# Start-up fills on the Pool engine and their semaphore waits in the fused grouped-conv and NVFP4 feed-forward kernel

A Trainium2 kernel in raw Bass, reviewed for correctness before it was run.

## The reference

~~~python
import numpy as np
import jax
import jax.numpy as jnp
def _softmax(x, axis=-1):
    return jax.nn.softmax(x, axis=axis)
def _gelu(x):
    return jax.nn.gelu(x, approximate=True)
def _silu(x):
    return jax.nn.silu(x)
def _sigmoid(x):
    return jax.nn.sigmoid(x)
def _layernorm(x, axis=-1, eps=1e-05):
    m = jnp.mean(x, axis=axis, keepdims=True)
    v = jnp.var(x, axis=axis, keepdims=True)
    return (x - m) / jnp.sqrt(v + eps)
def _scatter_add(tgt, idx, src, axis=0):
    return tgt.at[idx].add(src)
def _segment_sum(src, seg, n):
    return jax.ops.segment_sum(src, seg, n)
kernel_name = 'mk_adaln_ffn_d1_seqx_r4_01771c'
def setup_inputs(seed: int=0):
    np.random.seed(seed)
    _w = jnp.asarray
    def _rec_inputs():
        import jax
        import jax.numpy as jnp
        _rk = jax.random.key(seed)
        x = -0.000125 + 0.9999 * jax.random.normal(jax.random.fold_in(_rk, 1), (32, 64, 1024), jnp.float32)
        _lenS = 64 - jax.random.randint(jax.random.fold_in(_rk, 7), (32,), 0, max(1, 64 // 4) + 1, jnp.int32)
        _lenS2 = 64 - jax.random.randint(jax.random.fold_in(_rk, 8), (32,), 0, max(1, 64 // 4) + 1, jnp.int32)
        cond_128 = 0.0061147 + 1.02565 * jax.random.normal(jax.random.fold_in(_rk, 11), (32, 128), jnp.float32)
        fside_S_0 = -0.022604 + 0.987366 * jax.random.normal(jax.random.fold_in(_rk, 12), (64,), jnp.float32)
        return (x, cond_128, fside_S_0)
    x, cond_128, fside_S_0 = _rec_inputs()
    def _L0_cond_setup():
        import jax, jax.numpy as jnp
        import numpy as np
        from jax import lax
        N, C_IN, L = (32, 64, 1024)
        C_OUT, K, GROUPS = (64, 9, 4)
        C_DIM, PAD, STRIDE = (128, 4, 1)
        key = jax.random.key(seed)
        k1, k2, k3, k4, k5 = jax.random.split(key, 5)
        x = jax.random.normal(k1, (N, C_IN, L), dtype=jnp.float32)
        c = jax.random.normal(k2, (N, C_DIM), dtype=jnp.float32)
        weight = jax.random.normal(k3, (C_OUT, C_IN // GROUPS, K), dtype=jnp.float32)
        c_weight = jax.random.normal(k4, (C_OUT, C_DIM), dtype=jnp.float32)
        bias = jax.random.normal(k5, (C_OUT,), dtype=jnp.float32)
        return {'x': x, 'c': c, 'weight': weight, 'c_weight': c_weight, 'bias': bias}
    _L0_cond_all = _L0_cond_setup()
    _L0_cond_in = {k: v for k, v in _L0_cond_all.items() if k in ('weight', 'c_weight')}
    del _L0_cond_all
    def _L0_ffn_setup():
        import jax, jax.numpy as jnp
        import numpy as np
        F8_MAX = 448.0
        F4_MAX = 6.0
        BLOCK = 16
        _LEVELS = jnp.array([0.0, 0.5, 1.0, 1.5, 2.0, 3.0, 4.0, 6.0], dtype=jnp.float32)
        _MIDS = (_LEVELS[:-1] + _LEVELS[1:]) * 0.5
        def _e2m1_round(a):
            s = jnp.sign(a)
            m = jnp.clip(jnp.abs(a), 0.0, F4_MAX)
            idx = jnp.searchsorted(_MIDS, m, side='left')
            return s * jnp.take(_LEVELS, idx)
        def _e4m3(x):
            return jnp.clip(x, -F8_MAX, F8_MAX).astype(jnp.float8_e4m3fn).astype(jnp.float32)
        def nvfp4_fake_quant(x, s2):
            shp = x.shape
            K = shp[-1]
            xb = x.reshape(shp[:-1] + (K // BLOCK, BLOCK))
            amax = jnp.max(jnp.abs(xb), axis=-1, keepdims=True)
            sf = _e4m3(amax * s2 / F4_MAX)
            scale = sf / s2
            safe = jnp.where(scale > 0.0, scale, 1.0)
            q = _e2m1_round(xb / safe)
            deq = jnp.where(scale > 0.0, q * scale, 0.0)
            return deq.reshape(shp)
        key = jax.random.key(seed)
        kx, kw, kb, ks = jax.random.split(key, 4)
        K, N = (1024, 1024)
        x = jax.random.normal(kx, (4, 512, K), dtype=jnp.float32)
        weight = jax.random.uniform(kw, (N, K), dtype=jnp.float32)
        bias = jax.random.uniform(kb, (N,), dtype=jnp.float32)
        dummy = jax.random.uniform(ks, (1, K), dtype=jnp.float32)
        s_in2 = (F8_MAX * F4_MAX / jnp.max(jnp.abs(dummy))).reshape(1)
        return {'x': x, 'weight': weight, 'bias': bias, 's_in2': s_in2}
    _L0_ffn_all = _L0_ffn_setup()
    _L0_ffn_in = {k: v for k, v in _L0_ffn_all.items() if k in ('weight', 'bias', 's_in2')}
    del _L0_ffn_all
    return {'x': x, 'cond_128': cond_128, 'fside_S_0': fside_S_0, 'L0_cond_weight': _L0_cond_in['weight'], 'L0_cond_c_weight': _L0_cond_in['c_weight'], 'L0_ffn_weight': _L0_ffn_in['weight'], 'L0_ffn_bias': _L0_ffn_in['bias'], 'L0_ffn_s_in2': _L0_ffn_in['s_in2']}
def reference(x, cond_128, fside_S_0, L0_cond_weight, L0_cond_c_weight, L0_ffn_weight, L0_ffn_bias, L0_ffn_s_in2):
    import jax
    import jax.numpy as jnp
    def _L0_cond_ref(x, c, weight, c_weight, bias):
        import jax, jax.numpy as jnp
        import numpy as np
        from jax import lax
        N, C_IN, L = (32, 64, 1024)
        C_OUT, K, GROUPS = (64, 9, 4)
        C_DIM, PAD, STRIDE = (128, 4, 1)
        out = lax.conv_general_dilated(x, weight, window_strides=(STRIDE,), padding=[(PAD, PAD)], dimension_numbers=('NCH', 'OIH', 'NCH'), feature_group_count=GROUPS)
        ctx = jnp.einsum('nd,od->no', c, c_weight)
        out = out + ctx[:, :, None] + bias[None, :, None]
        return out
    def _L0_ffn_ref(x, weight, bias, s_in2):
        import jax, jax.numpy as jnp
        import numpy as np
        F8_MAX = 448.0
        F4_MAX = 6.0
        BLOCK = 16
        _LEVELS = jnp.array([0.0, 0.5, 1.0, 1.5, 2.0, 3.0, 4.0, 6.0], dtype=jnp.float32)
        _MIDS = (_LEVELS[:-1] + _LEVELS[1:]) * 0.5
        def _e2m1_round(a):
            s = jnp.sign(a)
            m = jnp.clip(jnp.abs(a), 0.0, F4_MAX)
            idx = jnp.searchsorted(_MIDS, m, side='left')
            return s * jnp.take(_LEVELS, idx)
        def _e4m3(x):
            return jnp.clip(x, -F8_MAX, F8_MAX).astype(jnp.float8_e4m3fn).astype(jnp.float32)
        def nvfp4_fake_quant(x, s2):
            shp = x.shape
            K = shp[-1]
            xb = x.reshape(shp[:-1] + (K // BLOCK, BLOCK))
            amax = jnp.max(jnp.abs(xb), axis=-1, keepdims=True)
            sf = _e4m3(amax * s2 / F4_MAX)
            scale = sf / s2
            safe = jnp.where(scale > 0.0, scale, 1.0)
            q = _e2m1_round(xb / safe)
            deq = jnp.where(scale > 0.0, q * scale, 0.0)
            return deq.reshape(shp)
        s2_in = s_in2.reshape(())
        s2_w = F8_MAX * F4_MAX / jnp.max(jnp.abs(weight))
        x_dq = nvfp4_fake_quant(x, s2_in)
        w_dq = nvfp4_fake_quant(weight, s2_w)
        return jnp.einsum('bsk,nk->bsn', x_dq, w_dq) + bias
    x = x + _L0_ffn_ref(_L0_cond_ref(x, cond_128, L0_cond_weight, L0_cond_c_weight, fside_S_0), L0_ffn_weight, L0_ffn_bias, L0_ffn_s_in2)
    return x
_drawn_inputs = setup_inputs
def setup_inputs(seed=0):
    import zlib
    import numpy as np
    out = dict(_drawn_inputs(seed))
    spreads = {}
    factors = {'L0_ffn_bias': 55.043}
    for name, (base, spread) in spreads.items():
        noise = np.random.default_rng([zlib.crc32(name.encode()), seed]).standard_normal(out[name].shape)
        drawn = base * np.exp(spread * noise) if base else spread * noise
        out[name] = jnp.asarray(drawn.astype(out[name].dtype))
    for name, factor in factors.items():
        out[name] = (out[name] * factor).astype(out[name].dtype)
    return out
~~~

## The kernel before

This version failed with a data race:

~~~text
RaceCondition: Serialization hazard (Pool instruction with Q7 core 6 writing SBUF partitions 96-111 then Pool instruction with Q7 core 0 writing SBUF partitions 96-111): the earlier instruction is Pool instruction #8 and engine Pool is only synchronized with Pool instructions through #4 when the current instruction issues; two Q7 cores both reading, or both writing, the same 16 SBUF partitions at the same time can corrupt data and hang the Pool engine (seen on trn2 hardware). Make the Pool engine wait for the earlier instruction's completion before it issues the current one.
Earlier instruction:
I-251 :  PL Memset out=[dt.float32@ones_set:[[32, 128], [1, 32]]] mode=Const constant=1065353216  update:S[made]++1
Current instruction:
I-253 :  PL Memset out=[dt.float32@xin0_set+405764:[[4224, 32], [264, 16], [1, 4]]] mode=Const constant=0  update:S[made]++1
~~~

~~~python
from contextlib import ExitStack
import concourse.bass as bass
from concourse import mybir
ALU = mybir.AluOpType
ACT = mybir.ActivationFunctionType
AXX = mybir.AxisListType.X
F32 = mybir.dt.float32
BF16 = mybir.dt.bfloat16
U32 = mybir.dt.uint32
U16 = mybir.dt.uint16
P = 128
BANK = 512
F8_MAX = 448.0
F4_MAX = 6.0
QB = 16
F8_TINY = 2.0 ** -9
F8_NORMAL = 2.0 ** -6
ROUND_F8 = 1.5 * 2.0 ** 20
ROUND_F4 = 63.0
TIES_DOWN = 1.0 + 2.0 ** -21
def adaln_ffn(nc: bass.Bass, x, cond, fside, cw, ccw, w, wbias, s_in2, out):
    B, S, L = x.shape
    CO, CG, KT = cw.shape
    D = cond.shape[1]
    N = w.shape[0]
    G = S // CG
    PAD = KT // 2
    R = 8
    NK = P // B
    LK = L // NK
    HALO = LK + 2 * PAD
    NWIN = LK // R + 1
    PAIRS = 2 * G
    LP = LK // 2
    COLS = LP * CG
    NB = LP // QB
    SC = NB * CG
    HALF = COLS // 2
    BLK = R * CG
    PERBANK = BANK // BLK
    NT = N // P
    KTILES = L // P
    WS = NT * L // QB
    AT = CG // NK
    XT_STEPS = (NWIN + PERBANK - 1) // PERBANK
    RES = NT
    WU = NT // 2
    assert B * NK == P and CG * R == P and LP == P and CO == S and BLK == P and N == L
    with ExitStack() as ctx:
        def sb(name, shape, dt):
            return ctx.enter_context(nc.sbuf_tensor(name, shape, dt))
        def pb(name, shape, dt):
            return ctx.enter_context(nc.psum_tensor(name, shape, dt))
        def sem(name):
            return ctx.enter_context(nc.semaphore(name))
        ident = sb("ident", [P, P], F32)
        ident16 = sb("ident16", [P, P], BF16)
        ones = sb("ones", [P, B], F32)
        cond_in = sb("cond_in", [B, D], F32)
        ccw_in = sb("ccw_in", [CO, D], F32)
        fside_in = sb("fside_in", [1, CO], F32)
        cw_pad = sb("cw_pad", [CO, CG, KT + 2 * R], F32)
        cw_win = sb("cw_win", [CO, 2 * R, CG, R], F32)
        cond_t = sb("cond_t", [D, B], F32)
        ccw_t = sb("ccw_t", [D, CO], F32)
        offs = sb("offs", [B, 3, CO], F32)
        offs16 = sb("offs16", [3 * B, CO], BF16)
        offs_hi = sb("offs_hi", [B, 2, CO], BF16)
        spread = sb("spread", [3 * B, NK, B], BF16)
        toep = sb("toep", [P, G, 2, R, CG], F32)
        s2x = sb("s2x", [P, 1], F32)
        s2w = sb("s2w", [P, 1], F32)
        per6 = sb("per6", [P, 2], F32)
        rec_s2 = sb("rec_s2", [P, 2], F32)
        rec_up = sb("rec_up", [P, 2], F32)
        undo = sb("undo", [P, 1], F32)
        peak1 = sb("peak1", [P, 1], F32)
        peak_all = sb("peak_all", [P, 1], F32)
        rec_peak = sb("rec_peak", [P, 1], F32)
        bias_b = sb("bias_b", [P, N], F32)
        xin = [sb(f"xin{i}", [P, CG, HALO], F32) for i in range(2)]
        xwin = sb("xwin", [P, NWIN, CG, R], F32)
        xcol = sb("xcol", [P, NWIN, P], F32)
        w_in = sb("w_in", [P, NT, L], F32)
        peaks_x = [sb(f"peaks_x{i}", [P, SC], F32) for i in range(2)]
        peaks_w = sb("peaks_w", [P, WS], F32)
        sv = sb("sv", [P, WS], F32)
        se = sb("se", [P, WS], F32)
        sk = sb("sk", [P, WS], F32)
        st, sm = sv, se
        sf_x = [sb(f"sf_x{i}", [P, SC], BF16) for i in range(2)]
        inv_x = sb("inv_x", [P, SC], F32)
        sf_w = sb("sf_w", [P, WS], BF16)
        inv_w = sb("inv_w", [P, WS], F32)
        scaled = [sb(f"scaled{i}", [P, COLS], F32) for i in range(2)]
        q_top = sb("q_top", [P, COLS], BF16)
        q_lim = sb("q_lim", [P, COLS], BF16)
        q_add = sb("q_add", [P, COLS], BF16)
        q_sum = q_top
        q_val = sb("q_val", [P, COLS], BF16)
        coded = [sb(f"coded{i}", [P, COLS], BF16) for i in range(2)]
        xq_t = [sb(f"xq_t{i}", [P, 2, NK, CG, B], BF16) for i in range(2)]
        wq_t = sb("wq_t", [P, KTILES, N], BF16)
        rows = [w_in[:, i, :] for i in range(RES)]
        zsum = pb("zsum", [P, 4, BANK], F32)
        turn = [pb(f"turn{i}", [P, BANK], F32) for i in range(2)]
        ffn = [pb(f"ffn{i}", [P, BANK], F32) for i in range(2)]
        made = sem("made")
        small_in = sem("small_in")
        taps_in = sem("taps_in")
        xin_in = [sem(f"xin_in{i}") for i in range(2)]
        w_landed = [sem(f"w_landed{i}") for i in range(NT)]
        rows_in = [sem(f"rows_in{i}") for i in range(RES)]
        rows_out = [sem(f"rows_out{i}") for i in range(RES)]
        taps_cut = sem("taps_cut")
        turned = sem("turned")
        cleared = sem("cleared")
        windows_cut = sem("windows_cut")
        offs_step = sem("offs_step")
        offs_set = sem("offs_set")
        conv_done = sem("conv_done")
        ffn_done = sem("ffn_done")
        x_peak = sem("x_peak")
        w_peak = sem("w_peak")
        w_peak1 = sem("w_peak1")
        w_peak_all = sem("w_peak_all")
        consts = sem("consts")
        scale_step = sem("scale_step")
        was_scaled = sem("was_scaled")
        round_step = sem("round_step")
        x_coded = sem("x_coded")
        w_coded = sem("w_coded")
        biased = sem("biased")
        finished = sem("finished")
        x_tok = x.rearrange("b (g a q) l -> g a q b l", g=G, q=NK)
        out_tok = out.rearrange("b (g a q) l -> g a q b l", g=G, q=NK)
        hi = [scaled[i][:, :].bitcast(U16).rearrange("p (n two) -> p n two", two=2)[:, :, 1] for i in range(2)]
        def xstep(g):
            return XORDER[("x", g)]
        def qstep(i):
            return XORDER[("q", i)]
        order = [("x", 0)] + [("q", 0)] + [("w", j) for j in range(NT)] + [("x", 1)]
        for i in range(2, PAIRS + 1):
            if i % 2 and i // 2 + 1 < G:
                order.append(("x", i // 2 + 1))
            order.append(("q", i - 1))
        XORDER, at = {}, 4
        for kind, n in order:
            XORDER[(kind, n)] = at
            at += {"x": XT_STEPS, "q": 2, "w": 1}[kind]
        def unit_of_x(i):
            return i if i == 0 else i + WU
        def conv_free(i, c):
            return 2 * unit_of_x(i - 1) + c + 1
        block = ctx.enter_context(nc.Block())
        @block.sync
        def _(sp):
            sp.dma_start(cond_in[:], cond).then_inc(small_in, 16)
            sp.dma_start(ccw_in[:], ccw).then_inc(small_in, 16)
            sp.dma_start(fside_in[:], fside.rearrange("(a n) -> a n", a=1)).then_inc(small_in, 16)
            sp.dma_start(s2x[:], s_in2.rearrange("(a n) -> a n", a=1).broadcast_to([P, 1])).then_inc(small_in, 16)
            sp.wait_ge(made, 3)
            sp.dma_start(cw_pad[:, :, R:R + KT], cw).then_inc(taps_in, 16)
            def load_group(g):
                if g >= 2:
                    sp.wait_ge(windows_cut, 3 * (g - 1))
                for k in range(NK):
                    lo, hi_ = max(0, k * LK - PAD), min(L, (k + 1) * LK + PAD)
                    at = lo - (k * LK - PAD)
                    sp.dma_start(xin[g % 2][k * B:(k + 1) * B, :, at:at + hi_ - lo],
                                 x[:, g * CG:(g + 1) * CG, lo:hi_]).then_inc(xin_in[g % 2], 16)
            def load_rows(n):
                if n >= RES:
                    sp.wait_ge(rows_out[n % RES], 16 * NK * (n // RES))
                for q in range(NK):
                    sp.dma_start(rows[n % RES][q * B:(q + 1) * B, :],
                                 x_tok[n // AT, n % AT, q]).then_inc(rows_in[n % RES], 16)
            load_group(0)
            for j in range(NT):
                sp.dma_start(w_in[:, j, :], w[j * P:(j + 1) * P, :]).then_inc(w_landed[j], 16)
            sp.dma_start(bias_b[:], wbias.rearrange("(a n) -> a n", a=1).broadcast_to([P, N])).then_inc(small_in, 16)
            load_group(1)
            sp.wait_ge(was_scaled, 2 * (WU + 1))
            for n in range(RES):
                load_rows(n)
            for n in range(G * AT):
                if n % AT == 0 and 2 <= n // AT + 2 < G:
                    load_group(n // AT + 2)
                sp.wait_ge(finished, 2 * (n + 1))
                for q in range(NK):
                    sp.dma_start(out_tok[n // AT, n % AT, q],
                                 rows[n % RES][q * B:(q + 1) * B, :]).then_inc(rows_out[n % RES], 16)
                if n + RES < G * AT:
                    load_rows(n + RES)
            for i in range(RES):
                sp.wait_ge(rows_out[i], 16 * NK * (G * AT // RES))
        @block.gpsimd
        def _(pool):
            nc.gpsimd.memset(ident[:], 1.0).then_inc(made, 1)
            nc.gpsimd.memset(ident16[:], 1.0).then_inc(made, 1)
            nc.gpsimd.memset(cw_pad[:], 0.0).then_inc(made, 1)
            nc.gpsimd.memset(ones[:], 1.0).then_inc(made, 1)
            for i in range(2):
                nc.gpsimd.memset(xin[i][0:B, :, 0:PAD], 0.0).then_inc(made, 1)
                nc.gpsimd.memset(xin[i][P - B:P, :, HALO - PAD:HALO], 0.0).then_inc(made, 1)
            pool.wait_ge(made, 8)
            for m in (ident, ident16):
                nc.gpsimd.affine_select(out=m[:], in_=m[:], compare_op=ALU.is_equal, fill=0.0, base=0,
                                        pattern=[[-1, P]], channel_multiplier=1).then_inc(made, 1)
            pool.wait_ge(w_peak1, 1)
            nc.gpsimd.partition_all_reduce(peak_all[:], peak1[:], P, bass.bass_isa.ReduceOp.max).then_inc(w_peak_all, 1)
            pool.wait_ge(small_in, 16 * 5)
            for n in range(G * AT):
                pool.wait_ge(rows_in[n % RES], 16 * NK * (n // RES + 1))
                nc.gpsimd.tensor_tensor(rows[n % RES], rows[n % RES], bias_b[:], ALU.add).then_inc(biased, 1)
        @block.tensor
        def _(pe):
            step = [0]
            def turn_bank():
                n = step[0]
                step[0] += 1
                if n >= 2:
                    pe.wait_ge(cleared, n - 1)
                return turn[n % 2]
            def windows(g):
                for s in range(XT_STEPS):
                    t = turn_bank()
                    for i, v in enumerate(range(s * PERBANK, min(NWIN, (s + 1) * PERBANK))):
                        if v % 11 == 0:
                            pe.wait_ge(windows_cut, 3 * g + v // 11 + 1)
                        last = nc.tensor.transpose(t[:, i * P:(i + 1) * P],
                                                   xwin[:, v].rearrange("p c r -> p (c r)"), ident[:])
                    last.then_inc(turned, 1)
            def convolve(i, c):
                g, h = i // 2, i % 2
                if 2 * i + c >= 2:
                    pe.wait_ge(was_scaled, conv_free(i, c))
                for bb in range(2):
                    z = zsum[:, 2 * c + bb, :]
                    b0 = PERBANK * (4 * h + 2 * c + bb)
                    nc.tensor.matmul(z, spread[:].rearrange("p k b -> p (k b)"),
                                     offs16[:, None, g * CG:(g + 1) * CG].broadcast_to([3 * B, BANK // CG, CG]),
                                     start=True, stop=False)
                    pe.wait_ge(cleared, xstep(g) + min(b0 // PERBANK + 2, XT_STEPS))
                    tp = toep[:, g].rearrange("p s r o -> p (s r o)")
                    nc.tensor.matmul(z[:, 0:BLK], xcol[:, b0, :], tp[:, BLK:], start=False, stop=False)
                    for t in range(1, PERBANK):
                        nc.tensor.matmul(z[:, (t - 1) * BLK:(t + 1) * BLK], xcol[:, b0 + t, :], tp,
                                         start=False, stop=False)
                    last = nc.tensor.matmul(z[:, BANK - BLK:], xcol[:, b0 + PERBANK, :], tp[:, :BLK],
                                            start=False, stop=True)
                last.then_inc(conv_done, 1)
            def turn_codes(i):
                pe.wait_ge(x_coded, i + 1)
                v = coded[unit_of_x(i) % 2][:].rearrange("p (l o) -> p l o", o=CG)
                for o8 in range(2):
                    t = turn_bank()[:].bitcast(BF16)
                    for o in range(CG // 2):
                        last = nc.tensor.transpose(t[:, o * P:(o + 1) * P], v[:, :, o8 * (CG // 2) + o], ident16[:])
                    last.then_inc(turned, 1)
            def turn_weight(j):
                pe.wait_ge(w_coded, j // 2 + 1)
                t = turn_bank()[:].bitcast(BF16)
                cd = coded[(1 + j // 2) % 2]
                for kt in range(KTILES):
                    c0 = (j % 2) * L + kt * P
                    last = nc.tensor.transpose(t[:, kt * P:(kt + 1) * P], cd[:, c0:c0 + P], ident16[:])
                last.then_inc(turned, 1)
            def project(u):
                g, a, nh = u // (2 * AT), u // 2 % AT, u % 2
                if u >= 2:
                    pe.wait_ge(finished, u - 1)
                pe.wait_ge(cleared, qstep(2 * g + 1) + 2)
                for kt in range(KTILES):
                    lhs = xq_t[g % 2][:, kt % 2, kt // 2, a * NK:(a + 1) * NK, :].rearrange("p o b -> p (o b)")
                    last = nc.tensor.matmul(ffn[nh][:], lhs, wq_t[:, kt, nh * BANK:(nh + 1) * BANK],
                                            start=kt == 0, stop=kt == KTILES - 1)
                last.then_inc(ffn_done, 1)
            pe.wait_ge(made, 10)
            pe.wait_ge(small_in, 64)
            t = turn_bank()
            nc.tensor.transpose(t[:, 0:B], cond_in[:], ident[0:B, 0:B])
            nc.tensor.transpose(t[:, B:B + CO], ccw_in[:], ident[0:CO, 0:CO]).then_inc(turned, 1)
            pe.wait_ge(taps_cut, 2 * R)
            for part in range(2):
                t = turn_bank()
                for r in range(R):
                    u = (part + 1) * R - r - 1
                    last = nc.tensor.transpose(t[:, r * CO:(r + 1) * CO], cw_win[:, u].rearrange("p c r -> p (c r)"),
                                               ident[0:CO, 0:CO])
                last.then_inc(turned, 1)
            t = turn_bank()
            nc.tensor.matmul(t[0:B, 0:CO], cond_t[:], ccw_t[:], start=True, stop=False)
            nc.tensor.matmul(t[0:B, 0:CO], ones[0:1, 0:B], fside_in[:], start=False, stop=True).then_inc(turned, 1)
            windows(0)
            pe.wait_ge(offs_set, 6)
            for i in range(2):
                for c in range(2):
                    convolve(i, c)
                if i == 1:
                    turn_codes(0)
            for j in range(NT):
                turn_weight(j)
            windows(1)
            unit = 0
            for i in range(2, PAIRS + 3):
                if i < PAIRS:
                    convolve(i, 0)
                n = 4 if i >= 3 else 0
                for _ in range(n // 2):
                    project(unit)
                    unit += 1
                if i < PAIRS:
                    convolve(i, 1)
                if i % 2 and i // 2 + 1 < G:
                    windows(i // 2 + 1)
                for _ in range(n // 2):
                    project(unit)
                    unit += 1
                if i <= PAIRS:
                    turn_codes(i - 1)
        @block.scalar
        def _(act):
            step = [0]
            def next_bank():
                n = step[0]
                step[0] += 1
                act.wait_ge(turned, n + 1)
                return turn[n % 2]
            def cut_windows(g):
                act.wait_ge(xin_in[g % 2], 16 * NK * (g // 2 + 1))
                if g >= 1:
                    act.wait_ge(turned, xstep(g - 1) + XT_STEPS)
                for s in range(3):
                    src = xin[g % 2][:, :, R * 11 * s:R * 11 * (s + 1)].rearrange("p c (t r) -> p t c r", r=R)
                    nc.scalar.copy(xwin[:, 11 * s:11 * (s + 1)], src).then_inc(windows_cut, 1)
            def copy_windows(g):
                if g >= 1:
                    act.wait_ge(conv_done, 4 * g)
                for s in range(XT_STEPS):
                    n = min(NWIN, (s + 1) * PERBANK) - s * PERBANK
                    t = next_bank()
                    nc.scalar.copy(xcol[:, s * PERBANK:s * PERBANK + n, :],
                                   t[:, 0:n * P].rearrange("p (t m) -> p t m", m=P)).then_inc(cleared, 1)
            def copy_codes(i):
                g, h = i // 2, i % 2
                if g >= 2 and h == 0:
                    act.wait_ge(ffn_done, 2 * AT * (g - 1))
                for o8 in range(2):
                    t = next_bank()[:].bitcast(BF16).rearrange("p (o k b) -> p o k b", k=NK, b=B)
                    dst = xq_t[g % 2][:, h, :, o8 * (CG // 2):(o8 + 1) * (CG // 2), :]
                    nc.scalar.copy(dst.rearrange("p k o b -> p o k b"), t).then_inc(cleared, 1)
            def copy_weight(j):
                t = next_bank()[:].bitcast(BF16).rearrange("p (k n) -> p k n", n=P)
                nc.scalar.copy(wq_t[:, :, j * P:(j + 1) * P], t).then_inc(cleared, 1)
            act.wait_ge(taps_in, 16)
            for u in range(2 * R):
                nc.scalar.copy(cw_win[:, u], cw_pad[:, :, u + 1:u + 1 + R]).then_inc(taps_cut, 1)
            t = next_bank()
            nc.scalar.copy(cond_t[:], t[:, 0:B])
            nc.scalar.copy(ccw_t[:], t[:, B:B + CO]).then_inc(cleared, 1)
            for part in range(2):
                t = next_bank()
                dst = toep[:, :, 1 - part].rearrange("p g r o -> p r g o")
                nc.scalar.copy(dst, t[:].rearrange("p (r g o) -> p r g o", r=R, g=G)).then_inc(cleared, 1)
            t = next_bank()
            nc.scalar.copy(offs[:, 0], t[0:B, 0:CO]).then_inc(cleared, 1)
            for s in range(3):
                blk = slice(s * B, (s + 1) * B)
                nc.scalar.copy(spread[blk], ident16[blk, None, blk].broadcast_to([B, NK, B])).then_inc(offs_set, 1)
            cut_windows(0)
            act.wait_ge(offs_step, 4)
            nc.scalar.copy(offs16[0:B], offs_hi[:, 0]).then_inc(offs_set, 1)
            nc.scalar.copy(offs16[B:2 * B], offs_hi[:, 1]).then_inc(offs_set, 1)
            nc.scalar.copy(offs16[2 * B:], offs[:, 2]).then_inc(offs_set, 1)
            copy_windows(0)
            cut_windows(1)
            copy_codes(0)
            for j in range(NT):
                copy_weight(j)
            copy_windows(1)
            for i in range(2, PAIRS + 1):
                if i % 2 and i // 2 + 1 < G:
                    cut_windows(i // 2 + 1)
                    copy_windows(i // 2 + 1)
                copy_codes(i - 1)
        @block.vector
        def _(dve):
            steps = {"scale": 0, "round": 0, "half": 0}
            def scale_step_of(k, peaks, n, which, sf, inv):
                s0 = steps["scale"]
                if k:
                    dve.wait_ge(scale_step, s0)
                steps["scale"] += 1
                if k == 0:
                    ins = nc.vector.tensor_scalar(sv[:, :n], peaks, per6[:, which:which + 1], F8_MAX, ALU.mult, ALU.min)
                elif k == 1:
                    ins = nc.vector.tensor_scalar(se[:, :n].bitcast(U32), sv[:, :n].bitcast(U32), 0x7F800000, None,
                                                  ALU.bitwise_and)
                elif k == 2:
                    ins = nc.vector.tensor_scalar(sk[:, :n], se[:, :n], F8_NORMAL, ROUND_F8, ALU.max, ALU.mult)
                elif k == 3:
                    ins = nc.vector.tensor_tensor(st[:, :n], sv[:, :n], sk[:, :n], ALU.add)
                elif k == 4:
                    ins = nc.vector.tensor_tensor(sf, st[:, :n], sk[:, :n], ALU.subtract)
                elif k == 5:
                    ins = nc.vector.tensor_scalar(sm[:, :n], sf, F8_TINY, rec_up[:, which:which + 1], ALU.max, ALU.mult)
                else:
                    ins = nc.vector.reciprocal(inv, sm[:, :n])
                ins.then_inc(scale_step, 1)
            def round_step_of(k, n, sf_view, done):
                r0 = steps["round"]
                if k == 0:
                    dve.wait_ge(was_scaled, 2 * (n + 1))
                else:
                    dve.wait_ge(round_step, r0)
                steps["round"] += 2 if k == 2 else k < 5
                if k == 0:
                    nc.vector.tensor_scalar(q_top[:].bitcast(U16), hi[n % 2], 1, None,
                                            ALU.bitwise_or).then_inc(round_step, 1)
                elif k == 1:
                    nc.vector.tensor_scalar(q_lim[:], q_top[:], F4_MAX, -F4_MAX, ALU.min, ALU.max).then_inc(round_step, 1)
                elif k == 2:
                    nc.vector.tensor_scalar(q_add[:].bitcast(U16), q_lim[:].bitcast(U16), 0x7FFF, None,
                                            ALU.bitwise_and).then_inc(round_step, 1)
                    dve.wait_ge(round_step, r0 + 1)
                    nc.vector.tensor_scalar(q_add[:], q_add[:], 1.5, ROUND_F4, ALU.max,
                                            ALU.mult).then_inc(round_step, 1)
                elif k == 3:
                    nc.vector.tensor_tensor(q_sum[:], q_lim[:], q_add[:], ALU.add).then_inc(round_step, 1)
                elif k == 4:
                    nc.vector.tensor_tensor(q_val[:], q_sum[:], q_add[:], ALU.subtract).then_inc(round_step, 1)
                else:
                    dst, src, sf = sf_view
                    nc.vector.tensor_tensor(dst, src, sf, ALU.mult).then_inc(done, 1)
            def x_view(i):
                n = unit_of_x(i)
                v = lambda t: t[:].rearrange("p (l s) -> p l s", s=SC)
                return v(coded[n % 2]), v(q_val), sf_x[i % 2][:, None, :].broadcast_to([P, QB, SC])
            def w_view(m):
                nb = P // QB
                v = lambda t: t[:].rearrange("p (k l s) -> p k l s", l=QB, s=nb)
                sf = sf_w[:, m * SC:(m + 1) * SC].rearrange("p (k s) -> p k s", s=nb)
                return v(coded[(1 + m) % 2]), v(q_val), sf[:, :, None, :].broadcast_to([P, 2 * KTILES, QB, nb])
            def coded_free(n):
                if n < 2:
                    return
                m = n - 2
                if m == 0 or m > WU:
                    dve.wait_ge(turned, qstep(0 if m == 0 else m - WU) + 2)
                else:
                    dve.wait_ge(turned, XORDER[("w", 2 * m - 1)] + 1)
            def peak_x(i, c):
                dve.wait_ge(conv_done, 2 * i + c + 1)
                z = zsum[:, 2 * c:2 * c + 2, :].rearrange("p z n -> p (z n)")
                nc.vector.tensor_reduce(peaks_x[i % 2][:, c * SC // 2:(c + 1) * SC // 2].rearrange("p (t o) -> p t o", o=CG),
                                        z.rearrange("p (t l o) -> p t o l", l=QB, o=CG), AXX, ALU.max,
                                        apply_absolute_value=True).then_inc(x_peak, 1)
            def divide_x(i, c):
                n = unit_of_x(i)
                z = zsum[:, 2 * c:2 * c + 2, :].rearrange("p z n -> p (z n)").rearrange("p (t l o) -> p t l o", l=QB, o=CG)
                d = scaled[n % 2][:].rearrange("p (l t o) -> p t l o", t=NB, o=CG)[:, c * NB // 2:(c + 1) * NB // 2]
                v = inv_x[:, c * SC // 2:(c + 1) * SC // 2].rearrange("p (t o) -> p t o", o=CG)
                nc.vector.tensor_tensor(d, z, v[:, :, None, :].broadcast_to([P, NB // 2, QB, CG]),
                                        ALU.mult).then_inc(was_scaled, 1)
            def divide_w(m, j):
                n, nb = 1 + m, P // QB
                src = w_in[:, 2 * m + j, :].rearrange("p (s l) -> p s l", l=QB)
                d = scaled[n % 2][:, j * L:(j + 1) * L].rearrange("p (k l s) -> p k s l", l=QB, s=nb)
                v = inv_w[:, (2 * m + j) * (L // QB):(2 * m + j + 1) * (L // QB)]
                nc.vector.tensor_tensor(d, src.rearrange("p (k s) l -> p k s l", s=nb),
                                        v.rearrange("p (k s) -> p k s", s=nb)[:, :, :, None].broadcast_to([P, KTILES, nb, QB]),
                                        ALU.mult).then_inc(was_scaled, 1)
            def finish(u):
                n, nh = u // 2, u % 2
                dve.wait_ge(ffn_done, u + 1)
                if nh == 0:
                    dve.wait_ge(biased, n + 1)
                r = rows[n % RES][:, nh * BANK:(nh + 1) * BANK]
                nc.vector.scalar_tensor_tensor(r, ffn[nh][:], undo[:], r, ALU.mult, ALU.add).then_inc(finished, 1)
            dve.wait_ge(cleared, 4)
            nc.vector.tensor_copy(offs_hi[:, 0], offs[:, 0]).then_inc(offs_step, 1)
            dve.wait_ge(offs_step, 1)
            nc.vector.tensor_tensor(offs[:, 1], offs[:, 0], offs_hi[:, 0], ALU.subtract).then_inc(offs_step, 1)
            dve.wait_ge(offs_step, 2)
            nc.vector.tensor_copy(offs_hi[:, 1], offs[:, 1]).then_inc(offs_step, 1)
            dve.wait_ge(offs_step, 3)
            nc.vector.tensor_tensor(offs[:, 2], offs[:, 1], offs_hi[:, 1], ALU.subtract).then_inc(offs_step, 1)
            nc.vector.tensor_scalar(per6[:, 0:1], s2x[:], 1.0 / F4_MAX, None, ALU.mult).then_inc(consts, 1)
            nc.vector.reciprocal(rec_s2[:, 0:1], s2x[:]).then_inc(consts, 1)
            dve.wait_ge(consts, 2)
            nc.vector.tensor_scalar(rec_up[:, 0:1], rec_s2[:, 0:1], TIES_DOWN, None, ALU.mult).then_inc(consts, 1)
            for j in range(NT):
                dve.wait_ge(w_landed[j], 16)
                nc.vector.tensor_reduce(peaks_w[:, j * (L // QB):(j + 1) * (L // QB)],
                                        w_in[:, j, :].rearrange("p (s l) -> p s l", l=QB), AXX, ALU.max,
                                        apply_absolute_value=True).then_inc(w_peak, 1)
            dve.wait_ge(w_peak, NT)
            nc.vector.tensor_reduce(peak1[:], peaks_w[:], AXX, ALU.max).then_inc(w_peak1, 1)
            dve.wait_ge(consts, 3)
            for c in range(2):
                peak_x(0, c)
            dve.wait_ge(x_peak, 2)
            for k in range(7):
                scale_step_of(k, peaks_x[0][:], SC, 0, sf_x[0][:], inv_x[:])
            dve.wait_ge(scale_step, 7)
            for c in range(2):
                divide_x(0, c)
            dve.wait_ge(w_peak_all, 1)
            nc.vector.reciprocal(rec_peak[:], peak_all[:]).then_inc(consts, 1)
            dve.wait_ge(consts, 4)
            nc.vector.tensor_scalar(s2w[:], rec_peak[:], F8_MAX * F4_MAX, None, ALU.mult).then_inc(consts, 1)
            dve.wait_ge(consts, 5)
            nc.vector.tensor_scalar(per6[:, 1:2], s2w[:], 1.0 / F4_MAX, None, ALU.mult).then_inc(consts, 1)
            nc.vector.reciprocal(rec_s2[:, 1:2], s2w[:]).then_inc(consts, 1)
            dve.wait_ge(consts, 7)
            nc.vector.tensor_scalar(rec_up[:, 1:2], rec_s2[:, 1:2], TIES_DOWN, None, ALU.mult).then_inc(consts, 1)
            nc.vector.tensor_scalar(undo[:], rec_s2[:, 1:2], rec_s2[:, 0:1], None, ALU.mult).then_inc(consts, 1)
            dve.wait_ge(consts, 9)
            for k in range(7):
                scale_step_of(k, peaks_w[:], WS, 1, sf_w[:], inv_w[:])
                if k < 6:
                    round_step_of(k, 0, x_view(0), x_coded)
            dve.wait_ge(scale_step, 14)
            for j in range(2):
                divide_w(0, j)
            for m in range(WU):
                coded_free(1 + m)
                for k in range(6):
                    round_step_of(k, 1 + m, w_view(m), w_coded)
                    if m + 1 < WU and k in (0, 2):
                        divide_w(m + 1, k // 2)
            unit = 0
            for i in range(1, PAIRS + 3):
                if i < PAIRS:
                    peak_x(i, 0)
                fin = 2 if i >= 3 else 0
                for _ in range(fin):
                    finish(unit)
                    unit += 1
                if i < PAIRS:
                    peak_x(i, 1)
                    dve.wait_ge(x_peak, 2 * i + 2)
                if 1 < i <= PAIRS:
                    coded_free(unit_of_x(i - 1))
                for k in range(7):
                    if i < PAIRS:
                        scale_step_of(k, peaks_x[i % 2][:], SC, 0, sf_x[i % 2][:], inv_x[:])
                    if 1 < i <= PAIRS and k < 6:
                        round_step_of(k, unit_of_x(i - 1), x_view(i - 1), x_coded)
                if i < PAIRS:
                    dve.wait_ge(scale_step, 7 * (i + 2))
                    for c in range(2):
                        divide_x(i, c)
                for _ in range(fin):
                    finish(unit)
                    unit += 1
_INS = ["x", "cond_128", "fside_S_0", "L0_cond_weight", "L0_cond_c_weight", "L0_ffn_weight", "L0_ffn_bias", "L0_ffn_s_in2"]
_OUTS = [((32, 64, 1024), "float32")]
def kernel(**inputs):
    import numpy as _np
    import concourse.bacc as _bacc
    from concourse import mybir as _mybir
    from concourse.bass_utils import run_bass_kernel_spmd as _run
    nc = _bacc.Bacc("TRN2", target_bir_lowering=False, num_devices=1)
    arrays, args = {}, []
    for name in _INS:
        a = _np.ascontiguousarray(inputs[name])
        arrays[f"in_{name}_dram"] = a
        args.append(nc.dram_tensor(f"in_{name}_dram", a.shape, _mybir.dt.from_np(a.dtype), kind="ExternalInput").ap())
    for i, (shape, dtype) in enumerate(_OUTS):
        dt = _mybir.dt.from_np(_np.dtype(dtype))
        args.append(nc.dram_tensor(f"out_{i}_dram", shape, dt, kind="ExternalOutput").ap())
    adaln_ffn(nc, *args)
    r = _run(nc, [arrays], core_ids=[0])
    got = tuple(r.results[0][f"out_{i}_dram"] for i in range(len(_OUTS)))
    return got[0]
~~~

## The change

The kernel computes a grouped 1-D convolution with a conditioning offset, fake-quantises the result and the weights to NVFP4, projects, and adds bias and the residual. At start-up the Pool engine fills the identity matrices, the padded taps, a row of ones and the zero halo columns of the two `xin` buffers. The edit makes Pool wait on its own `made` counter before each halo memset. The fills over partitions 0–31 and 96–127 then never overlap another Pool fill handled by a different Q7 core.

~~~diff
--- before.py
+++ after.py
@@ -200,9 +200,11 @@
             nc.gpsimd.memset(ident16[:], 1.0).then_inc(made, 1)
             nc.gpsimd.memset(cw_pad[:], 0.0).then_inc(made, 1)
             nc.gpsimd.memset(ones[:], 1.0).then_inc(made, 1)
             for i in range(2):
+                pool.wait_ge(made, 4 + 2 * i)
                 nc.gpsimd.memset(xin[i][0:B, :, 0:PAD], 0.0).then_inc(made, 1)
+                pool.wait_ge(made, 5 + 2 * i)
                 nc.gpsimd.memset(xin[i][P - B:P, :, HALO - PAD:HALO], 0.0).then_inc(made, 1)
             pool.wait_ge(made, 8)
             for m in (ident, ident16):
                 nc.gpsimd.affine_select(out=m[:], in_=m[:], compare_op=ALU.is_equal, fill=0.0, base=0,
~~~

## The check

The check is the build for the chip, then a run in the instruction-level simulator with its race detector on. The run must end, and the outputs must be finite and agree with the reference within bounds. The ways it can end:

A. it passes
B. a data race: two accesses to the same memory (SBUF, PSUM or DRAM) that nothing orders, a PSUM bank conflict among them
C. a semaphore race: a wait that different increments can meet, or an increment or clear that is not ordered with a wait and can change what the wait sees
D. deadlock or hang: instructions wait on each other for ever, whether the build finds the cycle, the simulator stops, or the run times out
E. NaN or inf turns up in an output or on the way
F. wrong values: finite, but they differ from the reference by more than the check allows
G. a read of memory that was never written or still holds another tile's data, or an access out of bounds
H. the build refuses the kernel: no space, an operand or instruction that the hardware rules do not allow, or a check of the builder such as low-precision accumulation
I. the chip stops the program with an error

## The review, before the run

**The edited block.** `made` reaches 4 after `ident`, `ident16`, `cw_pad` and `ones`.
- With `i=0` the waits are 4 and 5; with `i=1` they are 6 and 7. Each memset adds one, so the following `wait_ge(made, 8)` is reachable.
- The reported pair, `ones` then `xin[0][96:128]`, is ordered by the wait for 5.
- `xin[1][96:128]` against the `affine_select` calls is ordered by the wait for 8.
- `cw_pad` starts at partition 0, so its cores are the native ones.
- The affine selects bring `made` to 10, which PE awaits.

**Later Pool instructions.**
- `partition_all_reduce` waits on `w_peak1`. The chain made 10 → PE → `turned` → ACT → `cleared` 4 → DVE → `w_peak1` orders it after the affine selects.
- The row adds wait on `rows_in`. SP issues those loads only after `was_scaled` 10, which DVE reaches after `w_peak_all`.
- Consecutive row adds cover all 128 partitions, so each core stays on its own.

**Halo data.** For k=0 the load writes columns 4–263; for k=3 it writes 0–259. The memsets own columns 0–3 and 260–263, so nothing overlaps, and later group loads keep the zeros. ACT's first `cut_windows` follows `turned` 1, hence made 10.

**Turn banks.** `XORDER` gives x0=4, q0=13, w0..7=15..22, x1=23, q1=32, x2=34, q2=43, q3=45, x3=47, q4=56, q5=58, q6=60, q7=62. The PE and ACT sequences match this order. `turn_bank` waits for `cleared` n-1, which frees the bank used two steps earlier.

**zsum.** `conv_free(1,c)` is 1 or 2 and `conv_free(2,c)` is 11 or 12. This matches the divide order of x0 (2), weights (8), then x1. Each half `c` has its own two banks.

**coded, scaled, xq_t, ffn.**
- `coded_free` waits for the transposes of the unit two back.
- `copy_codes` waits for `ffn_done` 8·(g-1).
- `project(u)` waits for `finished` u-1.
- 32 units are projected and 32 finished.

**rows over w_in.** `was_scaled` 10 means every `divide_w` is done. Reloads wait for the full `rows_out` count.

**Deadlock.** `load_group(3)` is issued after `finished` 8. Units 0–7 need nothing of group 3, so no cycle forms.

**Layout and numerics.**
- The tap index is ri-ro for the same window and 8+ri-ro for the next one, matching `toep` slots 1 and 0.
- Both operands of the projection use (l, t) order inside a K-tile.
- The F4 rounding was spot-checked near 2, 4 and 5 with both signs near 2 and 4. The forced odd bit and `TIES_DOWN` reproduce ties going down.
- Same-engine DVE read-after-write pairs carry `round_step`, `scale_step`, `consts`, `offs_step`, `w_peak`, `x_peak` or `was_scaled` waits.

**Space.** SBUF comes to about 204.5 KiB per partition and PSUM uses all eight banks. The earlier version already reached the simulator, and only waits were added.

**Least trusted place.** `pe.wait_ge(small_in, 64)` is meant to cover `cond_in`, `ccw_in`, `fside_in` and `s2x`.
- `bias_b` also increments `small_in`. SP issues it after waiting only for `made` 3, so nothing places it after PE's wait.
- With five increments of 16, any four give 64. Three small loads plus the bias load could satisfy the wait.
- The Trainium skill's page "DMA: Bandwidth & Descriptors" says DMAs from one issuing engine do not complete in order, and that two in flight on one semaphore can satisfy a wait early.
- DVE's read of `s2x` relies on the same wait through `cleared`.
- Every other DMA wait takes the full total of what can be in flight.
- In simulated time the bias load queues behind roughly 6 MB of x and weight loads, so the values should be right. A strict detector could still object. The earlier run stopped before this wait was exercised.

The Pool hazard itself is closed, and every other count works out. The remaining doubt is whether the detector rejects the shared `small_in` count.

Chances: A 0.51, B 0.09, C 0.27, D 0.03, E 0.01, F 0.05, G 0.02, H 0.01, I 0.01.

Forecast: A

## The result

The version failed with a semaphore race.

~~~text
SemaphoreRace: SP (I-70) increments semaphore 101:small_in from 64 to 80 and is not ordered after PE (I-302)'s wait for it >= 64, which can be met by SP (I-52) (incremented it to 16), SP (I-53) (incremented it to 32), SP (I-54) (incremented it to 48), SP (I-55) (incremented it to 64) and also by SP (I-53) (incremented it to 32), SP (I-54) (incremented it to 48), SP (I-55) (incremented it to 64) and this update: on hardware the wait may pass after either.
~~~

## The repair

A later version passed the same check. Against the failing version:

~~~diff
--- before.py
+++ after.py
@@ -107,6 +107,7 @@
         ffn = [pb(f"ffn{i}", [P, BANK], F32) for i in range(2)]
         made = sem("made")
         small_in = sem("small_in")
+        bias_in = sem("bias_in")
         taps_in = sem("taps_in")
         xin_in = [sem(f"xin_in{i}") for i in range(2)]
         w_landed = [sem(f"w_landed{i}") for i in range(NT)]
@@ -178,7 +179,7 @@
             load_group(0)
             for j in range(NT):
                 sp.dma_start(w_in[:, j, :], w[j * P:(j + 1) * P, :]).then_inc(w_landed[j], 16)
-            sp.dma_start(bias_b[:], wbias.rearrange("(a n) -> a n", a=1).broadcast_to([P, N])).then_inc(small_in, 16)
+            sp.dma_start(bias_b[:], wbias.rearrange("(a n) -> a n", a=1).broadcast_to([P, N])).then_inc(bias_in, 16)
             load_group(1)
             sp.wait_ge(was_scaled, 2 * (WU + 1))
             for n in range(RES):
@@ -211,7 +212,7 @@
                                         pattern=[[-1, P]], channel_multiplier=1).then_inc(made, 1)
             pool.wait_ge(w_peak1, 1)
             nc.gpsimd.partition_all_reduce(peak_all[:], peak1[:], P, bass.bass_isa.ReduceOp.max).then_inc(w_peak_all, 1)
-            pool.wait_ge(small_in, 16 * 5)
+            pool.wait_ge(bias_in, 16)
             for n in range(G * AT):
                 pool.wait_ge(rows_in[n % RES], 16 * NK * (n // RES + 1))
                 nc.gpsimd.tensor_tensor(rows[n % RES], rows[n % RES], bias_b[:], ALU.add).then_inc(biased, 1)
~~~

## Which parts matter

Each of these was run through the same check:

- only the part of the repair at lines 110 to 110 (from `taps_in = sem("taps_in")`) of the failing version: failed with a semaphore race, as before
- the repair without its part at lines 181 to 181 (from `sp.dma_start(bias_b[:], wbias.rearrange("(a n) -> a n", a=1).broadcast`) of the failing version: failed with a semaphore race, as before
- the repair without its part at lines 214 to 214 (from `pool.wait_ge(small_in, 16 * 5)`) of the failing version: deadlocked ("DeadlockException: Deadlock detected! / simulate(): machine quiescent with 12 timeline(s) still parked — deadlock: /   core 0 I-114: parked on SemWait { wait: SyncWait { sync_type: semaphore, id: 149, ant_name: Some("finished"), wait_mode: sem_ge_imm, wait_value: Some(2), wait_reg: None }, receive_overhead_ns: 0 }")

## Why

**The fault.** `small_in` counts five DMA loads. Four are issued first on the sync queue: `cond_in`, `ccw_in`, `fside_in` and `s2x`. The fifth is `sp.dma_start(bias_b[:], wbias...).then_inc(small_in, 16)`, issued after `load_group(0)` and the eight weight loads.

PE waits with `pe.wait_ge(small_in, 64)`, meaning "the first four have landed". Each load adds 16, so any four of the five make 64.

**Why nothing orders them.** Before the bias load SP waits only for `made` to reach 3. `load_group(0)` takes no wait because `g >= 2` is false, and the weight loads take none. Nothing makes SP hold the bias load until PE has passed its wait.

**How the message comes about.** I-70 is the increment from 64 to 80, so it is the fifth one on `small_in`, the bias load. I-52 to I-55 are the four early loads.

The tool gives two sets that meet the threshold: I-52 to I-55, or I-53 to I-55 plus I-70. In the second set I-52, the first load, is missing. That is `cond_in`, which PE's first transpose reads.

**What the edit had to do with it.** Nothing. The shared count and both of its waits stand unchanged in the earlier version, whose run stopped at the Pool hazard. The added `made` waits are kept in the version that passed.

**The repair.** The bias load gets its own semaphore.
- The line that removes the race is the bias DMA's `.then_inc(bias_in, 16)`. After it `small_in` totals exactly 64, and PE's wait can only be met by all four early loads. Without this part the run failed with the same semaphore race.
- `pool.wait_ge(bias_in, 16)` keeps the ordering of `bias_b` and gives Pool a reachable threshold. Left out, Pool waits for 80 on a semaphore that stops at 64, and the run deadlocked.
- The declaration `bias_in = sem("bias_in")` is needed for the name, but alone it left the race as before.

**The deadlock in the partial run.** Pool's `wait_ge(small_in, 16 * 5)` stands before its row adds, so `biased` never rises. DVE's `finish` waits for `biased` before it increments `finished`. SP, having issued its row loads, reaches `sp.wait_ge(finished, 2 * (n + 1))` with n = 0 and parks at 2, as printed. The other eleven parked timelines are not shown; the chain back to Pool is read from the code.

This is a cure. The wait now has one meaning; no check was bypassed.

**Not settled.** No run shows whether the failing version would have produced wrong values. A one-line alternative, raising PE's wait to 80, would also need every increment and forms no visible cycle, at the price of holding PE for the bias load. It was not run.

## On a chip

It could do harm on a chip: PE might transpose `cond_in`, or later DVE might read `s2x`, before the data has landed, giving wrong values with no error. The Trainium skill's page "DMA: Bandwidth & Descriptors" states that completion is not in order per issuing engine and that early engine increments of one DMA can fill the count for another on the same semaphore. The bias load is issued behind the group-0 and weight loads, so the window is probably rare; nothing shown measures it.

## The review in hindsight

The review named the cause exactly: "With five increments of 16, any four give 64", under the least trusted place, and it gave C 0.27. It then chose A.

The step that went wrong was weighing simulated time: "In simulated time the bias load queues behind roughly 6 MB of x and weight loads, so the values should be right." That speaks to wrong values, not to a semaphore race. Whether the detector judges by order or by timing was left as "A strict detector could still object".

The earlier failure already pointed to the answer. Its message argues from synchronisation, "engine Pool is only synchronized with Pool instructions through #4", and reports no wrong value in that run, only that such a pair "can corrupt data". The review had itself established that nothing places the bias load after PE's wait. It had also noted that "The earlier run stopped before this wait was exercised", so the unchanged line had earned no credit from that run. Those findings together should have made C the forecast.

The checks on the Pool edit were right, and the version that passed keeps those lines unchanged.

## What to carry to other kernels

For every semaphore shared by several DMAs, add up all increments that can have been issued by the time each wait passes, those already landed included. If a wait's threshold is less than that total, a later load can stand in for an earlier one unless its issue is ordered after the wait, or after the landing of all the loads that the wait counts. Give the later load its own semaphore, and move every wait that counted it in the same edit; moving the increment alone turned the race into a deadlock here. When a fix removes the first reported hazard, check the unchanged code that the earlier run never got past.
